# A change to a kernel

A Trainium2 kernel in raw Bass. Each change is traced through the code before it is run; then its result is given, and at the end why.

## The inputs

From the reference program:

~~~python
kernel_name = 'mk_adj_preln_d1_adj_256_28811c'
_drawn_inputs = setup_inputs
def setup_inputs(seed: int = 0):
    np.random.seed(seed)
    _w = jnp.asarray
    def _rec_inputs():
        import jax
        import jax.numpy as jnp
        _gk = jax.random.key(seed)
        x = -0.0005207 + 1.001 * jax.random.normal(jax.random.fold_in(_gk, 1), (8192, 256), jnp.float32)
        _w = (1.0 + jnp.arange(8192, dtype=jnp.float32)) ** -0.5
        _w = _w / _w.mean()
        _pij = jnp.clip(0.000488281 * _w[:, None] * _w[None, :], 0.0, 1.0)
        _a = jax.random.uniform(jax.random.fold_in(_gk, 2), (8192, 8192)) < _pij
        adj = _a.astype(jnp.int32)
        return x, adj
    x, adj = _rec_inputs()
    def _L0_gnn_setup():
        import jax, jax.numpy as jnp
        import numpy as np
        N, IN_DIM, OUT_DIM = (8192, 256, 256)
        NEG_INF = -1000000000.0
        key = jax.random.key(seed)
        k1, k2, k3, k4 = jax.random.split(key, 4)
        X = jax.random.normal(k1, (N, IN_DIM), dtype=jnp.float32)
        A = jax.random.randint(k2, (N, N), 0, 2).astype(jnp.int32)
        W_fc = jax.random.normal(k3, (IN_DIM, OUT_DIM), dtype=jnp.float32) * (1.0 / np.sqrt(IN_DIM))
        b_fc = jnp.zeros((OUT_DIM,), dtype=jnp.float32)
        w_att = jax.random.normal(k4, (2 * OUT_DIM,), dtype=jnp.float32) * (1.0 / np.sqrt(2 * OUT_DIM))
        b_att = jnp.zeros((), dtype=jnp.float32)
        return {'X': X, 'A': A, 'W_fc': W_fc, 'b_fc': b_fc, 'w_att': w_att, 'b_att': b_att}
    _L0_gnn_all = _L0_gnn_setup()
    _L0_gnn_in = {k: v for k, v in _L0_gnn_all.items() if k in ('W_fc', 'b_fc', 'w_att', 'b_att', )}
    del _L0_gnn_all
    return {
        "x": x,
        "adj": adj,
        "L0_gnn_W_fc": _L0_gnn_in["W_fc"],
        "L0_gnn_b_fc": _L0_gnn_in["b_fc"],
        "L0_gnn_w_att": _L0_gnn_in["w_att"],
        "L0_gnn_b_att": _L0_gnn_in["b_att"],
    }
def setup_inputs(seed=0):
    import zlib
    import numpy as np
    out = dict(_drawn_inputs(seed))
    spreads = {'L0_gnn_b_fc': (0.0, 0.1)}
    factors = {}
    for name, (base, spread) in spreads.items():
        noise = np.random.default_rng([zlib.crc32(name.encode()), seed]).standard_normal(out[name].shape)
        drawn = base * np.exp(spread * noise) if base else spread * noise
        out[name] = jnp.asarray(drawn.astype(out[name].dtype))
    for name, factor in factors.items():
        out[name] = (out[name] * factor).astype(out[name].dtype)
    return out
~~~

## The kernel

This version passes the check below. Parts that the changes do not touch are left out, as marked.

~~~python
from contextlib import ExitStack
import concourse.bass as bass
from concourse import mybir
ALU = mybir.AluOpType
ACT = mybir.ActivationFunctionType
AX = mybir.AxisListType
F32, F16, I32 = mybir.dt.float32, mybir.dt.float16, mybir.dt.int32
F8, BF16 = mybir.dt.float8e4, mybir.dt.bfloat16
P = 128
N = 8192
D = 256
NT = N // P
KH = D // P
LN_EPS = 1e-5
NV = D + 1
NE = D + 2
PITCH = 264
HIGH = PITCH
GT = 4
NG = NT // GT
DC = GT // 2
Q = 4
QP = P // Q
F = P // QP
CW = N // Q
PACK = 4
CWORDS = CW // PACK
PAIRS = NT // 2
QUARTER_ORDER = (0, 2, 1, 3)
RAW_TILES = 4
RAW = RAW_TILES * F
AHEAD = 6
RING = 4
UNROLL = 8
FIRST_ROWS = 3
PAIRS_G = GT // 2
STATS_AFTER = {0: (1,), 1: (2,), 2: (3,), 3: (4, 5), 4: (6,), 5: (7, 8), 6: (9,), 7: (10,), 9: (11,), 11: (12,), 12: (13,), 13: (14,), 14: (15,)}
EARLY_STEPS = [0] * 7 + [2, 3, 2, 3, 1, 1, 1, 1, 3]
LAST_PIECE = 12
PIECES = [(0, 2), (2, 4)] + [(t, t + 4) for t in range(4, NT - LAST_PIECE, 4)] + [(NT - LAST_PIECE, NT)]
SHIFT = 8
TOP = 32768.0
TINY = 1e-20
RSTD_STEPS = 5
EPI_STEPS = 7
NEG_INF = -1e9
MAX_SPREAD = 6.0
MAX_DEPTH = 1e8
MIN_G, MAX_G = 1e-12, 1e15
GEN_STEPS = 7
def build(nc, x, adj, w_fc, b_fc, w_att, b_att, scratch, out):
    with ExitStack() as ctx:
        def sb(name, shape, dt=F32):
            return ctx.enter_context(nc.sbuf_tensor(name, shape, dt))
        def sem(name):
            return ctx.enter_context(nc.semaphore(name))
# ... lines 57 to 61 left out
        mean_var = sb("mean_var", [P, NG, GT, 2])
        neg_mean = sb("neg_mean", [P, NG, GT - DC])
        std = sb("std", [P, NT])
        rstd = sb("rstd", [P, NT])
        var_eps = sb("var_eps", [P, GT])
        newton = sb("newton", [P, GT])
        y_t = sb("y_t", [P, 2, 2 * D])
        w_ext = sb("w_ext", [P, KH, NE])
        wa_b = sb("wa_b", [P, 2 * D])
        b_all = sb("b_all", [P, D])
        g_part = sb("g_part", [P, GT, D])
        ident = sb("ident", [P, P])
        ones_n = sb("ones_n", [P, P])
# ... lines 75 to 77 left out
        g_bound = sb("g_bound", [P, 1])
# ... lines 79 to 85 left out
        row_shift = sb("row_shift", [P, 1])
        checks = sb("checks", [P, 4])
        direct = sb("direct", [P, 1], I32)
# ... lines 89 to 96 left out
        late = sb("late", [P, 3 * GT, D])
        g_ext = g_mem[:, SHIFT:]
# ... lines 99 to 108 left out
        g_sum, g_mean = late[:, 10], late[:, 11]
# ... lines 110 to 116 left out
        gen_turned = y_t[:, :, 0:P]
        row_max, neg_row_max = den, lonely
        acc = ctx.enter_context(nc.psum_tensor("acc", [P, RING, 512], F32))
        turn_acc = ctx.enter_context(nc.psum_tensor("turn_acc", [P, 2, 512], F32))
        side_acc = ctx.enter_context(nc.psum_tensor("side_acc", [P, 2, 512], F32))
        g_acc = acc
        extremes_all = side_acc[:, 1, D:D + 3]
# ... lines 124 to 139 left out
        var_ready = sem("var_ready")
        std_ready = sem("std_ready")
        rstd_step = sem("rstd_step")
        neg_mean_ready = sem("neg_mean_ready")
        y_dve = sem("y_dve")
        y_act = sem("y_act")
        yt_psum = sem("yt_psum")
        yt_ready = sem("yt_ready")
        g_psum = sem("g_psum")
        g_ready = sem("g_ready")
        part_sum = sem("part_sum")
        g_sum_ready = sem("g_sum_ready")
        g_mean_psum = sem("g_mean_psum")
        g_mean_ready = sem("g_mean_ready")
# ... lines 154 to 156 left out
        extremes_all_ready = sem("extremes_all_ready")
        neg_m_ready = sem("neg_m_ready")
# ... lines 159 to 163 left out
        masked = sem("masked")
# ... lines 165 to 168 left out
        shift_step = sem("shift_step")
        check_step = sem("check_step")
# ... lines 171 to 190 left out
        def load_tile(i, slot):
            for q in QUARTER_ORDER:
                nc.gpsimd.dma_start(raw[q * QP:(q + 1) * QP, F * slot:F * (slot + 1)], adj_quarters[i, q]).then_inc(raw_in[slot], 16)
        def wait(eng, s, count):
            if not isinstance(count, int) or count > 0:
                eng.wait_ge(s, count)
# ... lines 197 to 247 left out
        def _(pool):
            nc.gpsimd.memset(ident[:], 0.0).then_inc(ident_ready, 1)
            pool.wait_ge(ident_ready, 1)
            nc.gpsimd.affine_select(out=ident[:], in_=ident[:], compare_op=ALU.not_equal, fill=1.0, base=0,
                                    pattern=[[-1, P]], channel_multiplier=1).then_inc(ident_ready, 1)
            pool.wait_ge(x_in[NG - 1], 16)
            for i in range(RAW_TILES):
                load_tile(i, i)
            pool.wait_ge(g_ready, GT)
            nc.gpsimd.tensor_copy(g_part[:], g_ext[:, 0:GT, 0:D]).then_inc(part_sum, 1)
            def add_group(g):
                pool.wait_ge(g_ready, GT * (g + 1))
                pool.wait_ge(part_sum, g)
                nc.gpsimd.tensor_tensor(g_part[:], g_part[:], g_ext[:, bass.ds(g * GT, GT), 0:D], ALU.add).then_inc(part_sum, 1)
            with pool.Fori(1, 7) as g:
                add_group(g)
            pool.wait_ge(masked, F)
            load_tile(RAW_TILES, 0)
            with pool.Fori(7, 12) as g:
                add_group(g)
            pool.wait_ge(masked, 2 * F)
            load_tile(RAW_TILES + 1, 1)
            with pool.Fori(12, NG) as g:
                add_group(g)
            pool.wait_ge(part_sum, NG)
            nc.gpsimd.tensor_tensor(g_part[:, 0:2], g_part[:, 0:2], g_part[:, 2:4], ALU.add).then_inc(part_sum, 1)
            pool.wait_ge(part_sum, NG + 1)
            nc.gpsimd.tensor_tensor(g_sum, g_part[:, 0], g_part[:, 1], ALU.add).then_inc(g_sum_ready, 1)
            def next_tile(i, slot):
                pool.wait_ge(masked, F * (i - RAW_TILES + 1))
                load_tile(i, slot)
            with pool.If(is_direct(pool) > 0):
# ... lines 280 to 285 left out
        def _(pe):
            pe.wait_ge(ident_ready, 2)
            def turn(w, m):
                q = 2 * PAIRS_G * w + m
                g, k = 2 * w + m // PAIRS_G, m // PAIRS_G % 2
                if m % PAIRS_G == 0:
                    pe.wait_ge(y_dve, DC * (g + 1))
                else:
                    pe.wait_ge(y_act, (GT - DC) * (g + 1))
                wait(pe, yt_ready, q - 1)
                for n in range(2):
                    for h in range(KH):
                        mm = nc.tensor.transpose(turn_acc[:, m % 2, n * D + h * P:n * D + (h + 1) * P],
                                                 y[:, k, m % PAIRS_G * 2 + n, h * P:(h + 1) * P], ident[:])
                mm.then_inc(yt_psum, 1)
            def times_w(w, m):
                q = 2 * PAIRS_G * w + m
                pe.wait_ge(yt_ready, q + 1)
                for n in range(2):
                    t = 2 * q + n
                    wait(pe, g_ready, t - GT + 1)
                    for h in range(KH):
                        mm = nc.tensor.matmul(g_acc[:, (2 * m + n) % GT, 0:NE], y_t[:, m % 2, n * D + h * P:n * D + (h + 1) * P], w_ext[:, h],
                                              start=(h == 0), stop=(h == KH - 1))
                    mm.then_inc(g_psum, 1)
            def two_groups(w, last=False):
                for m in range(2 * PAIRS_G):
                    if not (last and m == 2 * PAIRS_G - 1):
                        turn(w, m + 1)
                    times_w(w, m)
            turn(0, 0)
            pe.wait_ge(w_ready, 1)
            two_groups(0)
            pe.wait_ge(w_sq_ready, 1)
            pe.wait_ge(consts, 2)
            for k in range(KH):
                mm = nc.tensor.matmul(side_acc[:, 0, 0:D], ones_n[:], w_sq[:, k], start=(k == 0), stop=(k == KH - 1))
            mm.then_inc(norms_psum, 1)
            with pe.Fori(1, NG // 2 - 1) as w:
                two_groups(w)
            two_groups(NG // 2 - 1, last=True)
            pe.wait_ge(extremes_ready, 3)
            nc.tensor.transpose(side_acc[0:3, 0, 0:P], extremes[:], ident[:]).then_inc(extremes_turned, 1)
            pe.wait_ge(max_step, 2)
            nc.tensor.matmul(extremes_all, ones_n[0:3, :], max_diag[:], start=True, stop=True).then_inc(extremes_all_ready, 1)
            def products(bank, slot, t):
                turned_t = at[:, slot, t // PACK, :, t % PACK]
                def low_product():
                    return nc.tensor.matmul(acc[:, bank, 0:D], turned_t, low[:, t], start=False, stop=False)
                def high_product():
                    return nc.tensor.matmul(acc[:, bank, 0:D + 2], turned_t, high_e[:, t], start=(t == 0), stop=(t == NT - 1))
                if t == 0:
                    high_product()
                    return low_product()
                low_product()
                return high_product()
            def direct_products():
                pe.wait_ge(es_ready, 3)
                for first, end in PIECES:
                    pe.wait_ge(lo_dve, end)
                    for row in range(FIRST_ROWS):
                        if first == 0:
                            pe.wait_ge(transposed, F * (row + 1))
                        for t in range(first, end):
                            mm = products(row, row, t)
                        if end == NT:
                            mm.then_inc(summed, 1)
                    if end == NT - LAST_PIECE:
                        pe.wait_ge(g_sum_ready, 1)
                        nc.tensor.matmul(side_acc[:, 1, 0:D], ones_n[:], g_sum, start=True, stop=True).then_inc(g_mean_psum, 1)
                def row_tile(i, bank, slot):
                    pe.wait_ge(transposed, F * (i + 1))
                    wait(pe, out_ready, i - RING + 1)
                    pe.nop(nofuse=True)
                    for t in range(NT):
                        mm = products(bank, slot, t)
                    mm.then_inc(summed, 1)
# ... lines 363 to 389 left out
        def _(act):
# ... lines 391 to 394 left out
            act.wait_ge(consts, 2)
            def deviation(g):
                act.wait_ge(var_ready, GT * (g + 1))
                nc.scalar.activation(std[:, bass.ds(GT * g, GT)], mean_var[:, bass.ds(g, 1), :, 1], ACT.Sqrt, bias=eps[:, 0:1]).then_inc(std_ready, 1)
            def centre(g, k, n):
                act.wait_ge(neg_mean_ready, g + 1)
                wait(act, yt_psum, PAIRS_G * (g - 1))
                nc.scalar.activation(y[:, k, n], g_ext[:, bass.ds(GT * g + n, 1), 0:D], ACT.Relu,
                                     bias=neg_mean[:, bass.ds(g, 1), n - DC:n - DC + 1]).then_inc(y_act, 1)
            def turned_y(q, slot):
                act.wait_ge(yt_psum, q + 1)
                wait(act, g_psum, 2 * (q - 1))
                nc.scalar.activation(y_t[:, slot], turn_acc[:, slot], ACT.Copy).then_inc(yt_ready, 1)
            def scaled_g(g, n):
                act.wait_ge(g_psum, GT * g + n + 1)
                act.wait_ge(rstd_step, RSTD_STEPS * (g + 1))
                nc.scalar.activation(g_ext[:, GT * g + n, 0:NE], g_acc[:, n, 0:NE], ACT.Copy, scale=rstd[:, bass.ds(GT * g + n, 1)]).then_inc(g_ready, 1)
            def group(w, k, last=False):
                g = 2 * w + k
                turned_y(PAIRS_G * g, 0)
                if not last:
                    deviation(g + 1)
                scaled_g(g - 1, 2)
                scaled_g(g - 1, 3)
                if not last:
                    centre(g + 1, 1 - k, 2)
                turned_y(PAIRS_G * g + 1, 1)
                scaled_g(g, 0)
                scaled_g(g, 1)
                if not last:
                    centre(g + 1, 1 - k, 3)
            deviation(0)
            centre(0, 0, 2)
            centre(0, 0, 3)
            turned_y(0, 0)
            turned_y(1, 1)
            deviation(1)
            centre(1, 1, 2)
            centre(1, 1, 3)
            scaled_g(0, 0)
            scaled_g(0, 1)
            group(0, 1)
            with act.Fori(1, 3) as w:
                for k in range(2):
                    group(w, k)
            for k in range(2):
                group(3, k)
            act.wait_ge(norm_max, 1)
            nc.scalar.activation(w_norm[:], w_norm_sq[:], ACT.Sqrt, scale=float(D * N)).then_inc(norm_root, 1)
            with act.Fori(4, NG // 2 - 1) as w:
                for k in range(2):
                    group(w, k)
            group(NG // 2 - 1, 0)
            group(NG // 2 - 1, 1, last=True)
            for n in range(2, GT):
                scaled_g(NG - 1, n)
            act.preload_act_table(ACT.Exp)
            act.wait_ge(neg_m_ready, 1)
            nc.scalar.activation(e[:], g_ext[:, :, D], ACT.Exp, bias=neg_m[:, 0:1]).then_inc(e_ready, 1)
            def high_part(w, n):
                t = UNROLL * w + n
                wait(act, lo_dve, t - SHIFT + 1)
                nc.scalar.activation(high[:, t], g_ext[:, t, 0:D], ACT.Copy, scale=es[:, bass.ds(t, 1)]).then_inc(hi_ready, 1)
# ... lines 458 to 460 left out
            def direct_parts():
                with act.Fori(1, NT // UNROLL) as w:
                    act.wait_ge(part_sum, 2 * w)
                    for n in range(UNROLL):
                        high_part(w, n)
                act.wait_ge(g_mean_psum, 1)
                nc.scalar.activation(g_mean, side_acc[:, 1, 0:D], ACT.Copy).then_inc(g_mean_ready, 1)
            def general_exponentials():
                def row_tile(w):
# ... lines 470 to 483 left out
        def _(dve):
            nc.vector.memset(ones_n[:], 1.0 / N).then_inc(consts, 1)
            nc.vector.memset(eps[:], LN_EPS).then_inc(consts, 1)
            def statistics(g, n):
                nc.vector.bn_stats(stats[:, n], g_ext[:, GT * g + n, 0:D]).then_inc(stats_done, 1)
            def aggregate(g, n):
                nc.vector.bn_aggr(mean_var[:, g, n], stats[:, n]).then_inc(var_ready, 1)
            def newton_step(g, step):
                group_rstd = rstd[:, GT * g:GT * (g + 1)]
                if step == 0:
                    dve.wait_ge(std_ready, g + 1)
                    nc.vector.reciprocal(group_rstd, std[:, GT * g:GT * (g + 1)]).then_inc(rstd_step, 1)
                if step == 1:
                    dve.wait_ge(rstd_step, RSTD_STEPS * g + 1)
                    nc.vector.tensor_tensor(newton[:], group_rstd, group_rstd, ALU.mult).then_inc(rstd_step, 1)
                    nc.vector.tensor_scalar(var_eps[:], mean_var[:, g, :, 1], LN_EPS, None, ALU.add).then_inc(rstd_step, 1)
                if step == 2:
                    dve.wait_ge(rstd_step, RSTD_STEPS * g + 3)
                    nc.vector.scalar_tensor_tensor(newton[:], newton[:], -0.5, var_eps[:], ALU.mult, ALU.mult).then_inc(rstd_step, 1)
                if step == 3:
                    dve.wait_ge(rstd_step, RSTD_STEPS * g + 4)
                    nc.vector.scalar_tensor_tensor(group_rstd, newton[:], 1.5, group_rstd, ALU.add, ALU.mult).then_inc(rstd_step, 1)
            def group_statistics(g, newton_of=None):
                if g == 0:
                    dve.wait_ge(x_first_in, 16)
                else:
                    dve.wait_ge(x_in[g], 16)
                for n in range(GT + 1):
                    if g == 0 and n == DC:
                        dve.wait_ge(x_in[0], 16)
                    if n < GT:
                        statistics(g, n)
                        if newton_of is not None:
                            newton_step(newton_of, n)
                    if n > 0:
                        dve.wait_ge(stats_done, GT * g + n)
                        aggregate(g, n - 1)
                dve.wait_ge(var_ready, GT * (g + 1))
                nc.vector.tensor_scalar(neg_mean[:, g], mean_var[:, g, DC:GT, 0], -1.0, None, ALU.mult).then_inc(neg_mean_ready, 1)
            def centre(g):
                dve.wait_ge(var_ready, GT * (g + 1))
                wait(dve, yt_psum, PAIRS_G * (g - 1))
                for n in range(DC):
                    nc.vector.tensor_scalar(y[:, g % 2, n], g_ext[:, GT * g + n, 0:D], mean_var[:, g, n, 0:1], 0.0,
                                            ALU.subtract, ALU.max).then_inc(y_dve, 1)
            def weights():
                dve.wait_ge(weights_in, 32)
                for j, half in ((0, 1), (1, 0)):
                    for k in range(KH):
                        last = nc.vector.tensor_tensor_reduce(out=w_prod[:, j, k], in0=w_ext[:, k, 0:D],
                                                              in1=wa_b[:, half * D:(half + 1) * D],
                                                              scale=1.0, scalar=0.0, op0=ALU.mult, op1=ALU.add,
                                                              accum_out=w_ext[:, k, D + j:D + j + 1])
                last.then_inc(w_ready, 1)
            def squares():
                nc.vector.tensor_tensor(w_sq, w_ext[:, :, 0:D], w_ext[:, :, 0:D], ALU.mult).then_inc(w_sq_ready, 1)
            def shift():
                dve.wait_ge(w_ready, 1)
                dve.wait_ge(biases_in, 32)
                for j in range(2):
                    nc.vector.tensor_tensor_reduce(out=w_prod[:, j, 0], in0=b_all[:], in1=wa_b[:, j * D:(j + 1) * D],
                                                   scale=1.0, scalar=0.0, op0=ALU.mult, op1=ALU.add,
                                                   accum_out=shift_terms[:, 1 + j:2 + j]).then_inc(shift_step, 1)
                dve.wait_ge(shift_step, 2)
                nc.vector.tensor_reduce(row_shift[:], shift_terms[:], AX.X, ALU.add).then_inc(shift_step, 1)
            def largest_norm():
                dve.wait_ge(norms_psum, 1)
                nc.vector.tensor_reduce(w_norm_sq[:], side_acc[:, 0, 0:D], AX.X, ALU.max).then_inc(norm_max, 1)
            def bound():
                dve.wait_ge(norm_root, 1)
                nc.vector.tensor_scalar(g_bound[:], w_norm[:], TINY, None, ALU.max).then_inc(bound_step, 1)
                dve.wait_ge(bound_step, 1)
                nc.vector.reciprocal(inv_bound[:], g_bound[:]).then_inc(bound_step, 1)
                dve.wait_ge(bound_step, 2)
                nc.vector.tensor_scalar(e_scale[:], inv_bound[:], TOP, None, ALU.mult).then_inc(bound_step, 1)
            def make_mask(i, f, slot, use):
                dve.wait_ge(raw_in[slot], 16 * Q * use)
                wait(dve, transposed, F * (i - 1) + f + 1)
                dve.nop(nofuse=True)
                nc.vector.tensor_scalar(mask[:, f], raw[:, F * slot + f], 0.0, None, ALU.is_gt, saturate=False).then_inc(masked, 1)
            def transpose_mask(i, slot, f):
                dve.wait_ge(masked, F * i + f + 1)
                wait(dve, summed, i - RING + 1)
                nc.vector.transpose(turned[:, slot, :, f], words[:, f]).then_inc(transposed, 1)
            def first_masks(j):
                i, f = j // (2 * F), j % F
                if j // F % 2 == 0:
                    make_mask(i, f, i, 1)
                else:
                    transpose_mask(i, i, f)
            group_statistics(0)
            centre(0)
            weights()
            group_statistics(1, newton_of=0)
            centre(1)
            squares()
            shift()
            group_statistics(2, newton_of=1)
            done = 0
            for g in range(2, NG):
                centre(g)
                ahead = STATS_AFTER.get(g, ())
                for k, later in enumerate(ahead):
                    group_statistics(later, newton_of=g if k == 0 else None)
# ... lines 588 to 591 left out
                for j in range(EARLY_STEPS[g]):
                    if not ahead:
                        newton_step(g, j)
                    first_masks(done + j)
                if not ahead:
                    for step in range(EARLY_STEPS[g], GT):
                        newton_step(g, step)
                done += EARLY_STEPS[g]
            dve.wait_ge(g_ready, NT)
            nc.vector.tensor_reduce(extremes[:, 0:1], g_ext[:, :, D], AX.X, ALU.max).then_inc(extremes_ready, 1)
            nc.vector.tensor_reduce(least[:], g_ext[:, :, D:NE].rearrange("p t c -> p c t"), AX.X, ALU.min).then_inc(extremes_ready, 1)
            dve.wait_ge(extremes_ready, 2)
            nc.vector.tensor_scalar(extremes[:, 1:3], least[:], -1.0, None, ALU.mult).then_inc(extremes_ready, 1)
# ... lines 605 to 609 left out
            dve.wait_ge(extremes_all_ready, 1)
            nc.vector.tensor_scalar(neg_m[:], extremes_all[:, 0:1], -1.0, None, ALU.mult).then_inc(neg_m_ready, 1)
            spread, depth = checks[:, 0:1], checks[:, 1:2]
            nc.vector.tensor_scalar(spread, extremes_all[:, 0:1], extremes_all[:, 1:2], MAX_SPREAD, ALU.add, ALU.is_le).then_inc(check_step, 1)
            dve.wait_ge(bound_step, 3)
            dve.wait_ge(e_ready, 1)
            nc.vector.tensor_scalar(es[:], e[:], e_scale[:, 0:1], None, ALU.mult).then_inc(es_ready, 1)
            nc.vector.tensor_scalar(e_high, e[:], TOP, None, ALU.mult).then_inc(es_ready, 1)
            dve.wait_ge(es_ready, 2)
            nc.vector.scalar_tensor_tensor(e_low, e[:], TOP, e_high, ALU.mult, ALU.subtract).then_inc(es_ready, 1)
            dve.wait_ge(shift_step, 3)
            nc.vector.scalar_tensor_tensor(depth, extremes_all[:, 1:2], extremes_all[:, 2:3], row_shift[:],
                                           ALU.add, ALU.subtract).then_inc(check_step, 1)
            dve.wait_ge(check_step, 2)
            nc.vector.tensor_scalar(depth, depth, MAX_DEPTH, None, ALU.is_le).then_inc(check_step, 1)
            nc.vector.tensor_scalar(checks[:, 2:3], g_bound[:], MIN_G, None, ALU.is_ge).then_inc(check_step, 1)
            nc.vector.tensor_scalar(checks[:, 3:4], g_bound[:], MAX_G, None, ALU.is_le).then_inc(check_step, 1)
            dve.wait_ge(check_step, 5)
            nc.vector.tensor_reduce(direct[:], checks[:], AX.X, ALU.min).then_inc(check_step, 1)
            def low_part(t):
                dve.wait_ge(hi_ready, t + 1)
                nc.vector.scalar_tensor_tensor(low[:, t], g_ext[:, t, 0:D], es[:, bass.ds(t, 1)], high[:, t],
                                               ALU.mult, ALU.subtract).then_inc(lo_dve, 1)
            def epilogue(w, n):
# ... lines 634 to 641 left out
                dve.wait_ge(epi_step, EPI_STEPS * i + 4)
                nc.vector.tensor_scalar(den[:], den[:], inv_bound[:, 0:1], None, ALU.mult).then_inc(epi_step, 1)
                dve.wait_ge(epi_step, EPI_STEPS * i + 5)
                nc.vector.reciprocal(rden[:], den[:]).then_inc(epi_step, 1)
                nc.vector.scalar_tensor_tensor(base, g_mean, lonely[:, 0:1], shifted, ALU.mult, ALU.add).then_inc(epi_step, 1)
                dve.wait_ge(epi_step, EPI_STEPS * i + 7)
                wait(dve, stored[n], 16 * w)
                nc.vector.scalar_tensor_tensor(y_out[:, n], acc[:, n, 0:D], rden[:, 0:1], base,
                                               ALU.mult, ALU.add).then_inc(out_ready, 1)
            def ring(w):
                for n in range(RING):
                    i = RING * w + n
                    for f in range(F):
                        make_mask(i, f, n, w + 1)
                    epilogue(w - 1, n)
                    for f in range(F):
                        transpose_mask(i, n, f)
# ... lines 659 to 664 left out
            def direct_rows():
# ... lines 666 to 671 left out
                dve.wait_ge(g_mean_ready, 1)
# ... lines 673 to 714 left out
_INS = ["x", "adj", "L0_gnn_W_fc", "L0_gnn_b_fc", "L0_gnn_w_att", "L0_gnn_b_att"]
def kernel(**inputs):
# ... lines 717 to 721 left out
    for name in _INS:
# ... lines 723 to 726 left out
        args.append(nc.dram_tensor(name, a.shape, mybir.dt.from_np(a.dtype), kind="ExternalInput").ap())
    args.append(nc.dram_tensor("scratch", (N,), F32, kind="Internal").ap())
    args.append(nc.dram_tensor("out", (N, D), F32, kind="ExternalOutput").ap())
# ... lines 730 to 733 left out
~~~

## The check

Each version is built for the chip and then run in the instruction-level simulator with its race detector on. The run must end, and the outputs must be finite and agree with the reference within bounds. A version can fail by a data race, a semaphore race, a deadlock, NaN or inf, wrong values, a read of memory that it has not written, or a refusal by the build. The simulator fills memory that was never written with NaN and refuses most reads of bytes that still belong to an earlier tile.

## Change 1, to the kernel above

~~~diff
--- before.py
+++ after.py
@@ -33,9 +33,9 @@
 RING = 4
 UNROLL = 8
 FIRST_ROWS = 3
-PAIRS_G = GT // 2
-STATS_AFTER = {0: (1,), 1: (2,), 2: (3,), 3: (4, 5), 4: (6,), 5: (7, 8), 6: (9,), 7: (10,), 9: (11,), 11: (12,), 12: (13,), 13: (14,), 14: (15,)}
-EARLY_STEPS = [0] * 7 + [2, 3, 2, 3, 1, 1, 1, 1, 3]
+JOIN = 16
+STATS_BEFORE = {1: (2,), 2: (3,), 3: (4,), 4: (5,), 5: (6, 7), 6: (8,), 7: (9, 10), 8: (11, 12), 10: (13,), 11: (14,), 12: (15,)}
+EARLY_STEPS = [0] * 9 + [3, 2, 2, 2, 4, 4, 4]
 LAST_PIECE = 12
 PIECES = [(0, 2), (2, 4)] + [(t, t + 4) for t in range(4, NT - LAST_PIECE, 4)] + [(NT - LAST_PIECE, NT)]
 SHIFT = 8
@@ -61,15 +61,16 @@
         stats = sb("stats", [P, GT, 6])
         mean_var = sb("mean_var", [P, NG, GT, 2])
         neg_mean = sb("neg_mean", [P, NG, GT - DC])
+        y_sums = sb("y_sums", [P, KH, NG])
+        y_sum = sb("y_sum", [P, KH])
         std = sb("std", [P, NT])
         rstd = sb("rstd", [P, NT])
-        var_eps = sb("var_eps", [P, GT])
-        newton = sb("newton", [P, GT])
-        y_t = sb("y_t", [P, 2, 2 * D])
+        newton = sb("newton", [P, 2, GT])
+        y_t = sb("y_t", [P, 2, KH, GT * P])
         w_ext = sb("w_ext", [P, KH, NE])
         wa_b = sb("wa_b", [P, 2 * D])
         b_all = sb("b_all", [P, D])
-        g_part = sb("g_part", [P, GT, D])
+        mean_rows = sb("mean_rows", [P, KH, P])
         ident = sb("ident", [P, P])
         ones_n = sb("ones_n", [P, P])
         eps = sb("eps", [P, 1])
@@ -94,7 +95,7 @@
         rden = sb("rden", [P, 1])
         lonely = sb("lonely", [P, 1])
         e_sums = sb("e_sums", [P, 2])
-        late = sb("late", [P, 3 * GT, D])
+        late = sb("late", [P, 3 * GT - 1, D])
         g_ext = g_mem[:, SHIFT:]
         slots = g_mem[:].rearrange("p t c -> p (t c)").bitcast(F16).rearrange("p (t c) -> p t c", c=2 * PITCH)
         low, high = slots[:, :, 0:D], slots[:, :, HIGH:HIGH + D]
@@ -106,7 +107,7 @@
         x_res, y_out = late[:, 0:RING], late[:, RING:2 * RING]
         shifted = late[:, 8]
         base = late[:, 9]
-        g_sum, g_mean = late[:, 10], late[:, 11]
+        g_mean = late[:, 10]
         w_work = turned[:, RING - 1].rearrange("p t f b -> p (t f b)").bitcast(F32).rearrange("p (j k d) -> p j k d", j=4, k=KH)
         w_prod, w_sq = w_work[:, 0:2], w_work[:, 2]
         gen_adj = raw[:, 0:2 * F].rearrange("p f c -> p (f c)").bitcast(I32)
@@ -114,13 +115,13 @@
         gen_scores = raw[:, 2 * F:RAW].rearrange("p f c -> p (f c)").bitcast(F32)
         gen_blocks = gen_scores.rearrange("p (a t) -> p t a", t=NT)
         gen_s_dst = turned[:].rearrange("p h t f b -> p (h t f b)").bitcast(F32)
-        gen_turned = y_t[:, :, 0:P]
+        gen_turned = y_t[:, :, 0, 0:P]
         row_max, neg_row_max = den, lonely
         acc = ctx.enter_context(nc.psum_tensor("acc", [P, RING, 512], F32))
         turn_acc = ctx.enter_context(nc.psum_tensor("turn_acc", [P, 2, 512], F32))
         side_acc = ctx.enter_context(nc.psum_tensor("side_acc", [P, 2, 512], F32))
         g_acc = acc
-        extremes_all = side_acc[:, 1, D:D + 3]
+        extremes_all = side_acc[:, 0, D:D + 3]
         weights_in = sem("weights_in")
         biases_in = sem("biases_in")
         x_in = [sem(f"x_in_{g}") for g in range(NG)]
@@ -140,15 +141,14 @@
         var_ready = sem("var_ready")
         std_ready = sem("std_ready")
         rstd_step = sem("rstd_step")
-        neg_mean_ready = sem("neg_mean_ready")
         y_dve = sem("y_dve")
         y_act = sem("y_act")
         yt_psum = sem("yt_psum")
         yt_ready = sem("yt_ready")
         g_psum = sem("g_psum")
         g_ready = sem("g_ready")
-        part_sum = sem("part_sum")
-        g_sum_ready = sem("g_sum_ready")
+        y_sum_step = sem("y_sum_step")
+        mean_rows_ready = sem("mean_rows_ready")
         g_mean_psum = sem("g_mean_psum")
         g_mean_ready = sem("g_mean_ready")
         extremes_ready = sem("extremes_ready")
@@ -253,26 +253,9 @@
             pool.wait_ge(x_in[NG - 1], 16)
             for i in range(RAW_TILES):
                 load_tile(i, i)
-            pool.wait_ge(g_ready, GT)
-            nc.gpsimd.tensor_copy(g_part[:], g_ext[:, 0:GT, 0:D]).then_inc(part_sum, 1)
-            def add_group(g):
-                pool.wait_ge(g_ready, GT * (g + 1))
-                pool.wait_ge(part_sum, g)
-                nc.gpsimd.tensor_tensor(g_part[:], g_part[:], g_ext[:, bass.ds(g * GT, GT), 0:D], ALU.add).then_inc(part_sum, 1)
-            with pool.Fori(1, 7) as g:
-                add_group(g)
-            pool.wait_ge(masked, F)
-            load_tile(RAW_TILES, 0)
-            with pool.Fori(7, 12) as g:
-                add_group(g)
-            pool.wait_ge(masked, 2 * F)
-            load_tile(RAW_TILES + 1, 1)
-            with pool.Fori(12, NG) as g:
-                add_group(g)
-            pool.wait_ge(part_sum, NG)
-            nc.gpsimd.tensor_tensor(g_part[:, 0:2], g_part[:, 0:2], g_part[:, 2:4], ALU.add).then_inc(part_sum, 1)
-            pool.wait_ge(part_sum, NG + 1)
-            nc.gpsimd.tensor_tensor(g_sum, g_part[:, 0], g_part[:, 1], ALU.add).then_inc(g_sum_ready, 1)
+            for i in range(RAW_TILES, AHEAD):
+                pool.wait_ge(masked, F * (i - RAW_TILES + 1))
+                load_tile(i, i % RAW_TILES)
             def next_tile(i, slot):
                 pool.wait_ge(masked, F * (i - RAW_TILES + 1))
                 load_tile(i, slot)
@@ -285,49 +268,47 @@
         @block.tensor
         def _(pe):
             pe.wait_ge(ident_ready, 2)
-            def turn(w, m):
-                q = 2 * PAIRS_G * w + m
-                g, k = 2 * w + m // PAIRS_G, m // PAIRS_G % 2
-                if m % PAIRS_G == 0:
-                    pe.wait_ge(y_dve, DC * (g + 1))
-                else:
-                    pe.wait_ge(y_act, (GT - DC) * (g + 1))
-                wait(pe, yt_ready, q - 1)
-                for n in range(2):
+            def turn(g, k):
+                pe.wait_ge(y_dve, DC * (g + 1))
+                pe.wait_ge(y_act, (GT - DC) * (g + 1))
+                wait(pe, yt_ready, KH * g)
+                for h in range(KH):
+                    for n in range(GT):
+                        mm = nc.tensor.transpose(turn_acc[:, h, n * P:(n + 1) * P], y[:, k, n, h * P:(h + 1) * P], ident[:])
+                    mm.then_inc(yt_psum, 1)
+            def times_w(g, k):
+                pe.wait_ge(yt_ready, KH * (g + 1))
+                for n in range(GT):
+                    wait(pe, g_ready, GT * (g - 1) + n + 1 + (n + 1) % 2)
                     for h in range(KH):
-                        mm = nc.tensor.transpose(turn_acc[:, m % 2, n * D + h * P:n * D + (h + 1) * P],
-                                                 y[:, k, m % PAIRS_G * 2 + n, h * P:(h + 1) * P], ident[:])
-                mm.then_inc(yt_psum, 1)
-            def times_w(w, m):
-                q = 2 * PAIRS_G * w + m
-                pe.wait_ge(yt_ready, q + 1)
-                for n in range(2):
-                    t = 2 * q + n
-                    wait(pe, g_ready, t - GT + 1)
-                    for h in range(KH):
-                        mm = nc.tensor.matmul(g_acc[:, (2 * m + n) % GT, 0:NE], y_t[:, m % 2, n * D + h * P:n * D + (h + 1) * P], w_ext[:, h],
+                        mm = nc.tensor.matmul(g_acc[:, n, 0:NE], y_t[:, k, h, n * P:(n + 1) * P], w_ext[:, h],
                                               start=(h == 0), stop=(h == KH - 1))
                     mm.then_inc(g_psum, 1)
-            def two_groups(w, last=False):
-                for m in range(2 * PAIRS_G):
-                    if not (last and m == 2 * PAIRS_G - 1):
-                        turn(w, m + 1)
-                    times_w(w, m)
             turn(0, 0)
             pe.wait_ge(w_ready, 1)
-            two_groups(0)
+            for g in range(2):
+                turn(g + 1, (g + 1) % 2)
+                times_w(g, g)
             pe.wait_ge(w_sq_ready, 1)
             pe.wait_ge(consts, 2)
             for k in range(KH):
                 mm = nc.tensor.matmul(side_acc[:, 0, 0:D], ones_n[:], w_sq[:, k], start=(k == 0), stop=(k == KH - 1))
             mm.then_inc(norms_psum, 1)
             with pe.Fori(1, NG // 2 - 1) as w:
-                two_groups(w)
-            two_groups(NG // 2 - 1, last=True)
+                for k in range(2):
+                    turn(2 * w + k + 1, 1 - k)
+                    times_w(2 * w + k, k)
+            turn(NG - 1, 1)
+            times_w(NG - 2, 0)
+            times_w(NG - 1, 1)
             pe.wait_ge(extremes_ready, 3)
             nc.tensor.transpose(side_acc[0:3, 0, 0:P], extremes[:], ident[:]).then_inc(extremes_turned, 1)
             pe.wait_ge(max_step, 2)
             nc.tensor.matmul(extremes_all, ones_n[0:3, :], max_diag[:], start=True, stop=True).then_inc(extremes_all_ready, 1)
+            pe.wait_ge(mean_rows_ready, KH)
+            for h in range(KH):
+                mm = nc.tensor.matmul(side_acc[:, 1, 0:D], mean_rows[:, h], w_ext[:, h, 0:D], start=(h == 0), stop=(h == KH - 1))
+            mm.then_inc(g_mean_psum, 1)
             def products(bank, slot, t):
                 turned_t = at[:, slot, t // PACK, :, t % PACK]
                 def low_product():
@@ -343,16 +324,17 @@
                 pe.wait_ge(es_ready, 3)
                 for first, end in PIECES:
                     pe.wait_ge(lo_dve, end)
-                    for row in range(FIRST_ROWS):
+                    for row in range(FIRST_ROWS if end >= JOIN else FIRST_ROWS - 1):
                         if first == 0:
                             pe.wait_ge(transposed, F * (row + 1))
-                        for t in range(first, end):
+                        begin = first
+                        if end == JOIN and row == FIRST_ROWS - 1:
+                            pe.wait_ge(transposed, F * FIRST_ROWS)
+                            begin = 0
+                        for t in range(begin, end):
                             mm = products(row, row, t)
                         if end == NT:
                             mm.then_inc(summed, 1)
-                    if end == NT - LAST_PIECE:
-                        pe.wait_ge(g_sum_ready, 1)
-                        nc.tensor.matmul(side_acc[:, 1, 0:D], ones_n[:], g_sum, start=True, stop=True).then_inc(g_mean_psum, 1)
                 def row_tile(i, bank, slot):
                     pe.wait_ge(transposed, F * (i + 1))
                     wait(pe, out_ready, i - RING + 1)
@@ -397,57 +379,56 @@
                 act.wait_ge(var_ready, GT * (g + 1))
                 nc.scalar.activation(std[:, bass.ds(GT * g, GT)], mean_var[:, bass.ds(g, 1), :, 1], ACT.Sqrt, bias=eps[:, 0:1]).then_inc(std_ready, 1)
             def centre(g, k, n):
-                act.wait_ge(neg_mean_ready, g + 1)
-                wait(act, yt_psum, PAIRS_G * (g - 1))
+                act.wait_ge(rstd_step, RSTD_STEPS * (g + 1))
+                wait(act, yt_psum, KH * (g - 1))
                 nc.scalar.activation(y[:, k, n], g_ext[:, bass.ds(GT * g + n, 1), 0:D], ACT.Relu,
-                                     bias=neg_mean[:, bass.ds(g, 1), n - DC:n - DC + 1]).then_inc(y_act, 1)
-            def turned_y(q, slot):
-                act.wait_ge(yt_psum, q + 1)
-                wait(act, g_psum, 2 * (q - 1))
-                nc.scalar.activation(y_t[:, slot], turn_acc[:, slot], ACT.Copy).then_inc(yt_ready, 1)
-            def scaled_g(g, n):
-                act.wait_ge(g_psum, GT * g + n + 1)
-                act.wait_ge(rstd_step, RSTD_STEPS * (g + 1))
-                nc.scalar.activation(g_ext[:, GT * g + n, 0:NE], g_acc[:, n, 0:NE], ACT.Copy, scale=rstd[:, bass.ds(GT * g + n, 1)]).then_inc(g_ready, 1)
-            def group(w, k, last=False):
-                g = 2 * w + k
-                turned_y(PAIRS_G * g, 0)
-                if not last:
-                    deviation(g + 1)
-                scaled_g(g - 1, 2)
-                scaled_g(g - 1, 3)
-                if not last:
-                    centre(g + 1, 1 - k, 2)
-                turned_y(PAIRS_G * g + 1, 1)
-                scaled_g(g, 0)
-                scaled_g(g, 1)
-                if not last:
-                    centre(g + 1, 1 - k, 3)
+                                     bias=neg_mean[:, bass.ds(g, 1), n - DC:n - DC + 1], scale=rstd[:, bass.ds(GT * g + n, 1)]).then_inc(y_act, 1)
+            def turned_y(g, k):
+                for h in range(KH):
+                    act.wait_ge(yt_psum, KH * g + h + 1)
+                    wait(act, g_psum, GT * (g - 1))
+                    nc.scalar.activation(y_t[:, k, h], turn_acc[:, h], ACT.Relu, accum_out=y_sums[:, h, bass.ds(g, 1)]).then_inc(yt_ready, 1)
+            def stored_g(g, m):
+                act.wait_ge(g_psum, GT * g + 2 * m + 2)
+                nc.scalar.activation(g_ext[:, bass.ds(GT * g + 2 * m, 2), 0:NE], g_acc[:, 2 * m:2 * m + 2, 0:NE], ACT.Copy).then_inc(g_ready, 2)
             deviation(0)
-            centre(0, 0, 2)
-            centre(0, 0, 3)
+            for n in range(DC, GT):
+                centre(0, 0, n)
+            deviation(1)
             turned_y(0, 0)
+            for n in range(DC, GT):
+                centre(1, 1, n)
             turned_y(1, 1)
-            deviation(1)
-            centre(1, 1, 2)
-            centre(1, 1, 3)
-            scaled_g(0, 0)
-            scaled_g(0, 1)
-            group(0, 1)
+            stored_g(0, 0)
+            deviation(2)
+            stored_g(0, 1)
+            for n in range(DC, GT):
+                centre(2, 0, n)
+            deviation(3)
+            def group(g, k, centred=True, deviated=True):
+                turned_y(g + 1, 1 - k)
+                if deviated:
+                    deviation(g + 3)
+                if centred:
+                    centre(g + 2, k, 2)
+                stored_g(g, 0)
+                if centred:
+                    centre(g + 2, k, 3)
+                stored_g(g, 1)
+            group(1, 1)
             with act.Fori(1, 3) as w:
                 for k in range(2):
-                    group(w, k)
-            for k in range(2):
-                group(3, k)
+                    group(2 * w + k, k)
             act.wait_ge(norm_max, 1)
             nc.scalar.activation(w_norm[:], w_norm_sq[:], ACT.Sqrt, scale=float(D * N)).then_inc(norm_root, 1)
-            with act.Fori(4, NG // 2 - 1) as w:
+            with act.Fori(3, NG // 2 - 2) as w:
                 for k in range(2):
-                    group(w, k)
-            group(NG // 2 - 1, 0)
-            group(NG // 2 - 1, 1, last=True)
-            for n in range(2, GT):
-                scaled_g(NG - 1, n)
+                    group(2 * w + k, k)
+            group(NG - 4, 0)
+            group(NG - 3, 1, deviated=False)
+            group(NG - 2, 0, centred=False, deviated=False)
+            stored_g(NG - 1, 0)
+            stored_g(NG - 1, 1)
             act.preload_act_table(ACT.Exp)
             act.wait_ge(neg_m_ready, 1)
             nc.scalar.activation(e[:], g_ext[:, :, D], ACT.Exp, bias=neg_m[:, 0:1]).then_inc(e_ready, 1)
@@ -460,7 +441,6 @@
                 high_part(0, n)
             def direct_parts():
                 with act.Fori(1, NT // UNROLL) as w:
-                    act.wait_ge(part_sum, 2 * w)
                     for n in range(UNROLL):
                         high_part(w, n)
                 act.wait_ge(g_mean_psum, 1)
@@ -489,20 +469,23 @@
             def aggregate(g, n):
                 nc.vector.bn_aggr(mean_var[:, g, n], stats[:, n]).then_inc(var_ready, 1)
             def newton_step(g, step):
-                group_rstd = rstd[:, GT * g:GT * (g + 1)]
+                group_rstd, half, mean, var = rstd[:, GT * g:GT * (g + 1)], newton[:, g % 2], mean_var[:, g, :, 0], mean_var[:, g, :, 1]
                 if step == 0:
                     dve.wait_ge(std_ready, g + 1)
                     nc.vector.reciprocal(group_rstd, std[:, GT * g:GT * (g + 1)]).then_inc(rstd_step, 1)
                 if step == 1:
                     dve.wait_ge(rstd_step, RSTD_STEPS * g + 1)
-                    nc.vector.tensor_tensor(newton[:], group_rstd, group_rstd, ALU.mult).then_inc(rstd_step, 1)
-                    nc.vector.tensor_scalar(var_eps[:], mean_var[:, g, :, 1], LN_EPS, None, ALU.add).then_inc(rstd_step, 1)
+                    nc.vector.scalar_tensor_tensor(half, var, LN_EPS, group_rstd, ALU.add, ALU.mult).then_inc(rstd_step, 1)
                 if step == 2:
+                    dve.wait_ge(rstd_step, RSTD_STEPS * g + 2)
+                    nc.vector.scalar_tensor_tensor(half, half, -0.5, group_rstd, ALU.mult, ALU.mult).then_inc(rstd_step, 1)
+                if step == 3:
                     dve.wait_ge(rstd_step, RSTD_STEPS * g + 3)
-                    nc.vector.scalar_tensor_tensor(newton[:], newton[:], -0.5, var_eps[:], ALU.mult, ALU.mult).then_inc(rstd_step, 1)
-                if step == 3:
+                    nc.vector.scalar_tensor_tensor(group_rstd, half, 1.5, group_rstd, ALU.add, ALU.mult).then_inc(rstd_step, 1)
+                if step == 4:
                     dve.wait_ge(rstd_step, RSTD_STEPS * g + 4)
-                    nc.vector.scalar_tensor_tensor(group_rstd, newton[:], 1.5, group_rstd, ALU.add, ALU.mult).then_inc(rstd_step, 1)
+                    nc.vector.scalar_tensor_tensor(neg_mean[:, g], mean[:, DC:GT], -1.0, rstd[:, GT * g + DC:GT * (g + 1)],
+                                                   ALU.mult, ALU.mult).then_inc(rstd_step, 1)
             def group_statistics(g, newton_of=None):
                 if g == 0:
                     dve.wait_ge(x_first_in, 16)
@@ -513,19 +496,18 @@
                         dve.wait_ge(x_in[0], 16)
                     if n < GT:
                         statistics(g, n)
-                        if newton_of is not None:
-                            newton_step(newton_of, n)
+                    if newton_of is not None:
+                        newton_step(newton_of, n)
                     if n > 0:
                         dve.wait_ge(stats_done, GT * g + n)
                         aggregate(g, n - 1)
-                dve.wait_ge(var_ready, GT * (g + 1))
-                nc.vector.tensor_scalar(neg_mean[:, g], mean_var[:, g, DC:GT, 0], -1.0, None, ALU.mult).then_inc(neg_mean_ready, 1)
             def centre(g):
-                dve.wait_ge(var_ready, GT * (g + 1))
-                wait(dve, yt_psum, PAIRS_G * (g - 1))
+                dve.wait_ge(rstd_step, RSTD_STEPS * g + 4)
+                wait(dve, yt_psum, KH * (g - 1))
                 for n in range(DC):
-                    nc.vector.tensor_scalar(y[:, g % 2, n], g_ext[:, GT * g + n, 0:D], mean_var[:, g, n, 0:1], 0.0,
-                                            ALU.subtract, ALU.max).then_inc(y_dve, 1)
+                    t = GT * g + n
+                    nc.vector.tensor_scalar(y[:, g % 2, n], g_ext[:, t, 0:D], mean_var[:, g, n, 0:1], rstd[:, t:t + 1],
+                                            ALU.subtract, ALU.mult).then_inc(y_dve, 1)
             def weights():
                 dve.wait_ge(weights_in, 32)
                 for j, half in ((0, 1), (1, 0)):
@@ -556,6 +538,14 @@
                 nc.vector.reciprocal(inv_bound[:], g_bound[:]).then_inc(bound_step, 1)
                 dve.wait_ge(bound_step, 2)
                 nc.vector.tensor_scalar(e_scale[:], inv_bound[:], TOP, None, ALU.mult).then_inc(bound_step, 1)
+                nc.vector.tensor_scalar(checks[:, 2:3], g_bound[:], MIN_G, None, ALU.is_ge).then_inc(check_step, 1)
+                nc.vector.tensor_scalar(checks[:, 3:4], g_bound[:], MAX_G, None, ALU.is_le).then_inc(check_step, 1)
+            def mean_row():
+                dve.wait_ge(yt_ready, KH * NG)
+                nc.vector.tensor_reduce(y_sum[:], y_sums[:], AX.X, ALU.add).then_inc(y_sum_step, 1)
+                dve.wait_ge(y_sum_step, 1)
+                for h in range(KH):
+                    nc.vector.tensor_scalar(mean_rows[:, h], ones_n[:], y_sum[:, h:h + 1], None, ALU.mult).then_inc(mean_rows_ready, 1)
             def make_mask(i, f, slot, use):
                 dve.wait_ge(raw_in[slot], 16 * Q * use)
                 wait(dve, transposed, F * (i - 1) + f + 1)
@@ -572,31 +562,35 @@
                 else:
                     transpose_mask(i, i, f)
             group_statistics(0)
+            weights()
+            for step in range(RSTD_STEPS):
+                newton_step(0, step)
             centre(0)
-            weights()
-            group_statistics(1, newton_of=0)
-            centre(1)
-            squares()
-            shift()
-            group_statistics(2, newton_of=1)
+            group_statistics(1)
             done = 0
-            for g in range(2, NG):
+            for g in range(1, NG):
+                before = STATS_BEFORE.get(g, ())
+                for k, later in enumerate(before):
+                    group_statistics(later, newton_of=g if k == 0 else None)
+                if not before:
+                    for step in range(RSTD_STEPS):
+                        newton_step(g, step)
+                        if step < EARLY_STEPS[g]:
+                            first_masks(done + step)
                 centre(g)
-                ahead = STATS_AFTER.get(g, ())
-                for k, later in enumerate(ahead):
-                    group_statistics(later, newton_of=g if k == 0 else None)
+                if g == 2:
+                    squares()
+                if g == 3:
+                    shift()
                 if g == 4:
                     largest_norm()
                 if g == 8:
                     bound()
-                for j in range(EARLY_STEPS[g]):
-                    if not ahead:
-                        newton_step(g, j)
-                    first_masks(done + j)
-                if not ahead:
-                    for step in range(EARLY_STEPS[g], GT):
-                        newton_step(g, step)
+                if before:
+                    for step in range(EARLY_STEPS[g]):
+                        first_masks(done + step)
                 done += EARLY_STEPS[g]
+            mean_row()
             dve.wait_ge(g_ready, NT)
             nc.vector.tensor_reduce(extremes[:, 0:1], g_ext[:, :, D], AX.X, ALU.max).then_inc(extremes_ready, 1)
             nc.vector.tensor_reduce(least[:], g_ext[:, :, D:NE].rearrange("p t c -> p c t"), AX.X, ALU.min).then_inc(extremes_ready, 1)
@@ -611,21 +605,19 @@
             nc.vector.tensor_scalar(neg_m[:], extremes_all[:, 0:1], -1.0, None, ALU.mult).then_inc(neg_m_ready, 1)
             spread, depth = checks[:, 0:1], checks[:, 1:2]
             nc.vector.tensor_scalar(spread, extremes_all[:, 0:1], extremes_all[:, 1:2], MAX_SPREAD, ALU.add, ALU.is_le).then_inc(check_step, 1)
+            dve.wait_ge(shift_step, 3)
+            nc.vector.scalar_tensor_tensor(depth, extremes_all[:, 1:2], extremes_all[:, 2:3], row_shift[:],
+                                           ALU.add, ALU.subtract).then_inc(check_step, 1)
+            dve.wait_ge(check_step, 4)
+            nc.vector.tensor_scalar(depth, depth, MAX_DEPTH, None, ALU.is_le).then_inc(check_step, 1)
+            dve.wait_ge(check_step, 5)
+            nc.vector.tensor_reduce(direct[:], checks[:], AX.X, ALU.min).then_inc(check_step, 1)
             dve.wait_ge(bound_step, 3)
             dve.wait_ge(e_ready, 1)
             nc.vector.tensor_scalar(es[:], e[:], e_scale[:, 0:1], None, ALU.mult).then_inc(es_ready, 1)
             nc.vector.tensor_scalar(e_high, e[:], TOP, None, ALU.mult).then_inc(es_ready, 1)
             dve.wait_ge(es_ready, 2)
             nc.vector.scalar_tensor_tensor(e_low, e[:], TOP, e_high, ALU.mult, ALU.subtract).then_inc(es_ready, 1)
-            dve.wait_ge(shift_step, 3)
-            nc.vector.scalar_tensor_tensor(depth, extremes_all[:, 1:2], extremes_all[:, 2:3], row_shift[:],
-                                           ALU.add, ALU.subtract).then_inc(check_step, 1)
-            dve.wait_ge(check_step, 2)
-            nc.vector.tensor_scalar(depth, depth, MAX_DEPTH, None, ALU.is_le).then_inc(check_step, 1)
-            nc.vector.tensor_scalar(checks[:, 2:3], g_bound[:], MIN_G, None, ALU.is_ge).then_inc(check_step, 1)
-            nc.vector.tensor_scalar(checks[:, 3:4], g_bound[:], MAX_G, None, ALU.is_le).then_inc(check_step, 1)
-            dve.wait_ge(check_step, 5)
-            nc.vector.tensor_reduce(direct[:], checks[:], AX.X, ALU.min).then_inc(check_step, 1)
             def low_part(t):
                 dve.wait_ge(hi_ready, t + 1)
                 nc.vector.scalar_tensor_tensor(low[:, t], g_ext[:, t, 0:D], es[:, bass.ds(t, 1)], high[:, t],
@@ -643,6 +635,7 @@
                 nc.vector.tensor_scalar(den[:], den[:], inv_bound[:, 0:1], None, ALU.mult).then_inc(epi_step, 1)
                 dve.wait_ge(epi_step, EPI_STEPS * i + 5)
                 nc.vector.reciprocal(rden[:], den[:]).then_inc(epi_step, 1)
+                dve.wait_ge(g_mean_ready, 1)
                 nc.vector.scalar_tensor_tensor(base, g_mean, lonely[:, 0:1], shifted, ALU.mult, ALU.add).then_inc(epi_step, 1)
                 dve.wait_ge(epi_step, EPI_STEPS * i + 7)
                 wait(dve, stored[n], 16 * w)
@@ -669,7 +662,6 @@
                     make_mask(3, f, 3, 1)
                 for f in range(F):
                     transpose_mask(3, 3, f)
-                dve.wait_ge(g_mean_ready, 1)
                 ring(1)
                 with dve.Fori(2, NT // RING) as w:
                     ring(w)
~~~

### Trace

1. Diff in order.
- Constants: `PAIRS_G` goes, `JOIN = 16`, `STATS_BEFORE`, new `EARLY_STEPS`.
- Buffers: `y_sums`, `y_sum`, `mean_rows` are new; `newton` doubles, `y_t` becomes [P,2,KH,512], `var_eps` and `g_part` go, `late` has 11 rows, `extremes_all` moves to bank 0 of `side_acc`.
- Semaphores: `neg_mean_ready`, `part_sum`, `g_sum_ready` go; `y_sum_step`, `mean_rows_ready` come.
- Pool: the running sum goes, loads of tiles 4 and 5 remain.
- PE: whole-group `turn` and `times_w`, mean matmul, row 2 joins at end 16.
- ACT: centre scales by `rstd`, `turned_y` applies Relu with `accum_out`, `stored_g` copies two banks and adds 2 to `g_ready`.
- DVE: five Newton steps, new centre, `mean_row`, reordered statistics and checks, `g_mean_ready` wait moved into `epilogue`.

2. Space. `y_t` +4096 B, `g_part` -4096, `mean_rows` +1024, `late` -1024, `y_sums` +128, `y_sum` +8, `newton` +16, `var_eps` -16: net +136 B per partition. The full total cannot be formed, since declarations such as `g_mem` are left out. `late` rows 0..7, 8, 9 and 10 are named in print; the definition of `y` is left out.

3. Arithmetic. Before, Relu(x-mean) was multiplied by W and then scaled by a positive rstd. Now y = (x-mean)·rstd, with ACT's half as rstd·x + neg_mean where `neg_mean` = -mean·rstd, and Relu at evacuation. Tiles from ACT pass Relu twice, which changes nothing. Newton: half=(var+eps)·r, then -0.5·half·r, then (half+1.5)·r: the same polynomial. The mean: `turn_acc[:, h]` has features on partitions and 512 nodes along the free dim, so `accum_out` sums over nodes per feature; `mean_rows` = sum/8192 broadcast over columns; its matmul with `w_ext[:, h, 0:D]` gives mean(y)·W on every partition, equal to the mean of g.

4. `rstd_step`. Each group adds exactly 5. Step 1 waits 5g+1, step 2 5g+2, step 3 5g+3, step 4 5g+4, so each read after write on DVE has its wait. For g=0 DVE centre waits 4 and ACT centre waits 5. `group_statistics` has GT+1=5 trips and now calls the step outside `if n < GT`, so steps 0..4 all occur. The read of `mean_var` is ordered through `std_ready`, which ACT raises after `var_ready`.

5. Does the removed `var_ready` wait leave `stats` exposed when groups 6 and 7 follow each other? Order is S0, S1 A0, S2 A1, S3 A2, A3. The wait for S3 covers A0 and A1, since VectorE is strict FIFO. In group 7, S0' and S1' write slots 0 and 1; the wait for S0' then covers A2 and A3 before S2'. No overlap remains.

6. `turn` and `turn_acc`. Four fp32 transposes of 128 columns fill one 2 KiB bank per h. `turn(g)` waits `yt_ready` 2g, so both banks of g-1 are evacuated: g=1 waits 2, g=15 waits 30. `y[:, k]` is rewritten after `yt_psum` 2(g-1), meaning turn(g-2) is done. `y_t[:, k]` is rewritten after `g_psum` 4(g-1), meaning times_w(g-2) is done.

7. `g_acc`. The wait values for n=0..3 are 4(g-1)+2, +2, +4, +4. For g=0 they are -2, -2, 0, 0 and skipped. For g=2 bank 0 waits 6, reached when `stored_g(1, 0)` completes. `stored_g(g, 0)` waits 4g+2, so banks 0 and 1 are finished while PE writes 2 and 3. A two-bank ACT read is legal; the Trainium skill, Advanced Engine Details, says one instruction may read several PSUM banks. The destination [P,2,258] matches. x in those rows has been consumed, since the products depend on it.

8. Is an increment of 2 from an ACT instruction legal? The Trainium skill's overview gives compute semaphores an increment of 1. The builder's printed interface takes a count, and no printed line shows it refusing 2. The count arithmetic in `times_w` is built for it; this stays the main open risk.

9. Deadlock at the start. DVE: stats 0, weights, Newton 0, centre 0, stats 1, then stats 2 with Newton 1. ACT: dev 0, centre 0, dev 1 (var 8, from stats 1), turned 0, centre 1 (`rstd_step` 10), turned 1, stored(0,0), dev 2 (var 12). DVE at g=2 waits `std_ready` 3 inside stats 3; dev 2 needs times_w(0), which needs turn(1), fed by centre 1. It proceeds. dev 3 follows ACT centre 2, which needs `rstd_step` 15 from that stats 3 pass.

10. Middle and end. ACT `group(g-2)` puts dev(g+1) before centre(g), so stats g+1 must be issued by iteration g. `STATS_BEFORE` gives 2,3,4,5,7,8,10,12 as last group after g=1..8; g=9 has 12, then 13, 14, 15 at 10, 11, 12. It holds. ACT covers groups 1, 2..5, 6..11, 12, 13, 14: dev ends at 15 in `group(12)`, centre 15 is in `group(13)`, turned 15 in `group(14)`. PE turns 3..14 in the loop, then 15, with times 14 and 15 after. `norm_max` comes from g=4 and ACT waits after group 5; `bound` at g=8 needs only that.

11. `side_acc`. The norms in bank 0 are read at g=4 before the extremes transpose. The `extremes_all` matmul follows `max_step` 2, whose raising lines are left out. It clears bank 0 bits but not data. The mean group is in bank 1, so DVE reads of `extremes_all` and the PE write sit in different banks. ACT reads bank 1 after `g_mean_psum`.

12. `mean_row` waits `yt_ready` 32, all 32 evacuations; `y_sum_step` orders the scalar read; `mean_rows_ready` 2 orders PE. PE gets there after the extremes work, which DVE issues independently.

13. Checks. `bound` gives 2, spread 3, depth 4, compare 5, reduce 6: the same total. `g_bound` is complete after `bound_step`; `row_shift` after `shift_step` 3.

14. Row 2. `PIECES` contains (12, 16), so `begin = 0` occurs once and t=0 starts bank 2 with `start`. `lo_dve` 16 and `transposed` 12 precede it. Early steps total 21: rows 0 and 1, four masks and one turn of row 2. The remaining three lie in lines left out before `direct_rows`. DVE has no `summed` wait for rows 0..3, so PE's join wait does not hold it. Slot 3, where `w_work` lives, is untouched early.

15. Removed waits. `part_sum` in `direct_parts` guarded the Pool's reads of `g_ext`, which no longer exist; `lo_dve` t-7 still guards the overlay. `epilogue` waits `g_mean_ready` before reading `g_mean`.

16. Weighing. No printed line yields a race, cycle or value error. The riskiest new access is the reuse of `g_acc` banks by `times_w`, closed by `wait(pe, g_ready, GT * (g - 1) + n + 1 + (n + 1) % 2)`. The remaining doubt is the increment of 2 and the hidden parts. A pass is expected.

Verdict before the run: it passes the check (chance of passing: 82 in 100).

### Result

The version passed the check. It also gave the right result on a Trainium2 chip.

## Why change 1 passed

A near version failed with a data race:

~~~text
PsumBankConflict: PSUM bank conflict (core 0): DVE READ(side_acc) and the earlier PE WRITE(side_acc) both use PSUM bank 7, partitions 0-31, and nothing orders them: the earlier instruction is PE instruction #262 and engine DVE is only synchronized with PE instructions through #260.
Prior Instruction I-581 :  PE Matmult out=[dt.float32@side_acc_set+512:[[1024, 128], [1, 256]]] in=[dt.float32@w_ext_set+258:[[516, 128], [1, 256]], dt.float32@mean_rows_set+128:[[256, 128], [1, 128]]] start_tensor_calc=False stop_tensor_calc=True tile_size=(128, 128) tile_position=(0, 0)  update:S[g_mean_psum]++1
[cut]
~~~

From that version to this one:

~~~diff
--- before.py
+++ after.py
@@ -122,5 +122,5 @@
         side_acc = ctx.enter_context(nc.psum_tensor("side_acc", [P, 2, 512], F32))
         g_acc = acc
-        extremes_all = side_acc[:, 1, D:D + 3]
+        extremes_all = side_acc[:, 0, D:D + 3]
         weights_in = sem("weights_in")
         biases_in = sem("biases_in")
~~~

The most fragile spot is the early mean matmul. PE now issues `nc.tensor.matmul(side_acc[:, 1, 0:D], mean_rows[:, h], w_ext[:, h, 0:D], ...)` right after the `extremes_all` matmul. DVE waits only for `extremes_all_ready`, then reads `extremes_all` for `neg_m`, `spread` and `depth`. Nothing orders those reads against the mean matmul.

`extremes_all = side_acc[:, 0, D:D + 3]` keeps them in another PSUM bank. In the near version the slice was in `side_acc[:, 1]`. Its message names PE instruction #262, the h=1 mean matmul, against a DVE read in bank 7, with DVE synchronized only through #260. The message names no DVE instruction; likely it is one of the three reads. Columns 0 to 255 and 256 to 258 are disjoint, but the Trainium skill's PSUM page says two engines collide by bank and quadrant, not by address.

The kernel before the change kept both in bank 1 safely. Its mean matmul stood in `direct_products`, after `pe.wait_ge(lo_dve, end)` with end 52, and DVE issues its `extremes_all` reads before any `low_part`. The new placement drops that order.

In the printed PE lines, bank 0 gets no write after the `extremes_all` matmul on the direct path. The earlier norms matmul and the extremes transpose come before it.

The trace in hindsight. Step 11 decided it: "DVE reads of extremes_all and the PE write sit in different banks". The recount agrees: +136 B, `g_ready` waits 4(g-1)+2 and 4(g-1)+4, early steps 21, `transposed` 12, check total 6. Step 11 left the lines that raise `max_step` unseen, and step 14 rested partly on lines left out before `direct_rows`. Step 8's doubt is settled: the build and simulator accepted `then_inc(g_ready, 2)` from an ACT instruction, and the separately reported chip run gave the right result. That sits beside the skill's overview, which gives compute semaphores an increment of 1. Step 11 did not say that moving the matmul out of `direct_products` removed the `lo_dve` ordering that had made the shared bank safe.

To carry over. When a matmul is moved earlier out of a block whose waits ordered it after another engine's PSUM reads, list every read of that bank by another engine and check that it has a wait or a different bank, even where the columns are disjoint.
